# A change to a kernel

A Trainium2 kernel in raw Bass. Each change is traced through the code before it is run; then its result is given, and at the end why.

## The inputs

From the reference program:

~~~python
kernel_name = 'mk_perceiver_d2_seqx_r8_75a08e'
~~~

The reference program's inputs, by name, type and shape:

~~~text
x: float32 [8, 32, 256]
ctx_2048: float32 [8, 512, 256]
mask_BxS2_bk0: bool [8, 512]
L0_xattn_ln_w: float32 [256]
L0_xattn_ln_b: float32 [256]
L0_xattn_wq: float32 [2048, 256]
L0_xattn_wq_scale: float32 []
L0_xattn_q_in_scale: float32 [256]
L0_xattn_wqx: float32 [2048, 256]
L0_xattn_wqx_scale: float32 []
L0_xattn_qx_in_scale: float32 [256]
L0_xattn_wk: float32 [1024, 256]
L0_xattn_wk_scale: float32 []
L0_xattn_k_in_scale: float32 [256]
L0_xattn_wv: float32 [1024, 256]
L0_xattn_wv_scale: float32 []
L0_xattn_v_in_scale: float32 [256]
L0_xattn_w_kv_x: float32 [2048, 256]
L0_xattn_qln_w: float32 [128]
L0_xattn_qln_b: float32 [128]
L0_xattn_kln_w: float32 [128]
L0_xattn_kln_b: float32 [128]
L0_xattn_qxln_w: float32 [128]
L0_xattn_qxln_b: float32 [128]
L0_xattn_kxln_w: float32 [128]
L0_xattn_kxln_b: float32 [128]
L0_xattn_wproj: float32 [256, 4096]
L0_xattn_proj_w_scale: float32 []
L0_xattn_proj_in_scale: float32 []
L0_xattn_proj_smooth: float32 [4096]
L0_attn_Wxproj: float32 [129, 256]
L0_attn_Winproj: float32 [64, 256]
L0_attn_Woutproj: float32 [256, 64]
L0_attn_conv_w: float32 [256, 1, 4]
L0_attn_conv_b: float32 [256]
L0_attn_A_log: float32 [64]
L0_attn_D: float32 [256]
L0_ffn_Wr: float32 [256, 8]
L0_ffn_Wg: float32 [8, 256, 256]
L0_ffn_Wu: float32 [8, 256, 256]
L0_ffn_Wd: float32 [8, 256, 256]
L1_attn_Wq: float32 [256, 256]
L1_attn_Wk: float32 [256, 64]
L1_attn_Wv: float32 [256, 64]
L1_attn_Wo: float32 [256, 256]
L1_ffn_lut: float32 [16]
L1_ffn_gate_idx: int32 [688, 256]
L1_ffn_up_idx: int32 [688, 256]
L1_ffn_down_idx: int32 [256, 688]
~~~

## The kernel

This version passes the check below. Parts that the changes do not touch are left out, as marked.

~~~python
from contextlib import ExitStack
import concourse.bass as bass
from concourse import mybir
fp32 = mybir.dt.float32
fp32r = mybir.dt.float32r
bf16 = mybir.dt.bfloat16
u16 = mybir.dt.uint16
u8 = mybir.dt.uint8
i32 = mybir.dt.int32
ALU = mybir.AluOpType
ACT = mybir.ActivationFunctionType
AX = mybir.AxisListType.X
DS = bass.DynSlice
B, S, C, NK = 8, 32, 256, 512
T = B * S
TT, CT, KT = T // 128, C // 128, NK // 128
# ... lines 17 to 24 left out
INTER, IPAD = 688, 768
IT = IPAD // 128
LUTN = 16
NLUT = 3 * CT * IPAD
# ... lines 29 to 32 left out
for _name, _w in [("ln_w", CT), ("ln_b", CT), ("in_scale", 4 * CT), ("qln_w", 1), ("qln_b", 1), ("kln_w", 1),
                  ("kln_b", 1), ("qxln_w", 1), ("qxln_b", 1), ("kxln_w", 1), ("kxln_b", 1), ("smooth", 2 * NH),
                  ("conv_w", 4 * CT), ("conv_b", CT), ("ssm_d", CT), ("w_scale", 4), ("proj_w_scale", 1),
                  ("proj_in_scale", 1), ("lut", LUTN), ("a_log", 1)]:
    COL[_name] = slice(_n, _n + _w)
# ... lines 38 to 40 left out
for _name, _w in [("ident", 128), ("ones", 128), ("center", 128), ("mixed", S), ("cos", S), ("sin", S), ("iota", LUTN)]:
    CONST[_name] = slice(_n, _n + _w)
# ... lines 43 to 45 left out
WORDS = [
# ... lines 47 to 61 left out
    ("lutw", NLUT, LOOP, LATE, "xs"), ("luttmp", 3 * CT * IPAD, LOOP, LATE),
    ("idx", NLUT // 4, LOOP, LATE), ("low_bit", NLUT // 4, LOOP, LATE),
    ("keysT", CT * B * NK, TAIL, LATE), ("mask", 2 * TT * NK, TAIL, LATE),
    ("h", TT * C, TAIL, LATE), ("hT", CT * T, TAIL, LATE), ("maskraw", TT * NK // 4, TAIL, TAIL),
# ... lines 66 to 68 left out
    ("ffn", 2 * IT * T, LATE, LATE), ("rot", 2 * 512 + 2 * 2 * 128 + 2 * 256 + 2 * C, LATE, LATE),
# ... lines 70 to 96 left out
def build(nc, io, out):
    ctx = ExitStack()
    with ctx:
# ... lines 100 to 111 left out
        PS = ctx.enter_context(nc.psum_tensor("PS", [128, 4096], fp32))
# ... lines 113 to 127 left out
        def bank(n, *dims):
            v = PS[:, n * 512:(n + 1) * 512]
            if len(dims) == 2:
                return v[:, 0:dims[0] * dims[1]].rearrange("p (a b) -> p a b", a=dims[0])
            if len(dims) == 3:
                return v[:, 0:dims[0] * dims[1] * dims[2]].rearrange("p (a b c) -> p a b c", a=dims[0], b=dims[1])
            return v
# ... lines 135 to 155 left out
        lut_gap = small(LUTN // 2)
# ... lines 157 to 167 left out
        h, hT = buf("h", TT, C), buf("hT", CT, T)
# ... lines 169 to 199 left out
        lut_added = [sem("lut_added0"), sem("lut_added1"), sem("lut_added2")]
# ... lines 201 to 217 left out
        def stats(dve, step, n, srcs, k):
            for i, src in enumerate(srcs):
# ... lines 220 to 275 left out
        idx = buf("idx", 3, CT * IPAD, dtype=u8)
        lutt = buf("luttmp", 3, CT * IPAD)
        low_bit = buf("low_bit", 3, CT * IPAD, dtype=u8)
        idx_raw = buf("luttmp", 3, CT * IPAD, dtype=i32)
        lutw = buf("lutw", 3, CT * IPAD)
# ... lines 281 to 292 left out
        def keep_clock(n, nb):
            for _ in range(n):
                nc.tensor.matmul(bank(nb), busy[:, 0:128], busy, start=True, stop=True)
        def loop_pe(pe, turn, mix_core, scores_core):
# ... lines 297 to 380 left out
            def project_core(parts):
# ... lines 382 to 384 left out
                for part in parts:
                    pe.wait_ge(catc_ready, part + 1)
                    for i in range(4 * part, 4 * part + 4):
                        for j in range(TT):
                            last = nc.tensor.matmul(o[:, j, :], catc[:, i, j * 128:j * 128 + 128], wpc[:, i, :],
                                                    start=i == 0 and j == 0, stop=i == NH - 1, skip_group_check=True)
# ... lines 391 to 534 left out
        def leaf(act, k, m):
# ... lines 536 to 539 left out
            else:
                act.wait_ge(lut_added[m], 16 * (k - 1))
            nc.scalar.activation(lutt[:, m, :], low_bit[:, m, :], ACT.Identity, scale=lut_gap[:, k:k + 1],
                                 bias=col("lut", 2 * k)).then_inc(lut_leaf, 1)
        def term(dve, k, m):
            dve.wait_ge(lut_leaf, 3 * k + m + 1)
            nc.vector.scalar_tensor_tensor(lutt[:, m, :] if k else lutw[:, m, :], idx[:, m, :], float(2 * k),
                                           lutt[:, m, :], ALU.is_equal, ALU.mult).then_inc(lut_term, 1)
        def add_terms(pool, k):
            for m in range(3):
                pool.wait_ge(lut_term, 3 * k + m + 1)
                pool.dma_start(lutw[:, m, :], lutt[:, m, :], accum_op=ALU.add).then_inc(lut_added[m], 16)
# ... lines 552 to 566 left out
        def loop_dve(dve, self_step, quantize_core):
# ... lines 568 to 682 left out
            def quantize_values(p, hf):
                heads = slice(8 * hf, 8 * hf + 8)
# ... lines 685 to 732 left out
            quantize_heads(6, 4, slice(0, NH))
            dve.wait_ge(pctx, 16)
            for hf in range(2):
                heads = slice(8 * hf, 8 * hf + 8)
# ... lines 737 to 739 left out
            for hf in range(2):
                dve.wait_ge(v_full, 8 + hf)
                quantize_heads(7, 7 if hf else 3, slice(8 * hf, 8 * hf + 8))
# ... lines 743 to 747 left out
            nc.vector.memset(nt[:, 29:30], 0.0).then_inc(loop_over, 1)
        keysT_all, keys_all = buf("keysT", CT, B, NK), buf("keys", B, KT, C)
        o_ = [0]
        def ssm(*dims):
            n = 1
            for d in dims:
                n *= d
            view = buf("moe", *dims, skip=o_[0])
            o_[0] += n
            return view
        w_ssm, w_ssmo = buf("ssmw", CT, 4 * SSM), buf("ssmw", C, skip=4 * CT * SSM)[0:SSM, :]
        hpad, xc, diagD = buf("hpad", CT, B, S + 3), ssm(CT, T), ssm(CT, 128)
        sx, sy, sz, su, sa = (ssm(T)[0:SSM, :] for _ in range(5))
        wr = buf("ssmw", CT, NE, skip=4 * CT * SSM + C)
        assert o_[0] <= 2 * 2 * CT * T, o_
        wgu = [buf(name, 2, CT * C, skip=2 * k * CT * C) for name in ("gu_a", "gu_b") for k in range(2)]
        wdn = buf("down", NE, CT * C)
        wgu_lo = [buf(name, 2, CT * C, skip=2 * k * CT * C, dtype=fp32r) for name in ("gu_a", "gu_b") for k in range(2)]
        wgu_hi = [buf("gu_hi", 2, CT * C, skip=2 * k * CT * C, dtype=fp32r) for k in range(2)]
        hT_hi, hT_lo = buf("hT_hi", CT, T, dtype=fp32r), buf("hT_lo", CT, T, dtype=fp32r)
        hT_hi_ready, hT_split, gu_hi_ready, gu_split = (sem(n) for n in (
            "hT_hi_ready", "hT_split", "gu_hi_ready", "gu_split"))
        sg = [buf("moe", CT, T, skip=2 * k * CT * T) for k in range(2)]
        am = [buf("moe", CT, T, skip=(2 * k + 1) * CT * T) for k in range(2)]
        mask = buf("mask", TT, NK)
        negm = buf("mask", TT, NK, skip=TT * NK)
        mask_u8 = buf("maskraw", TT, NK, dtype=u8)
        mask_raw = buf("maskraw", TT, NK // 4, dtype=i32)
        pr = buf("probs", TT, NK)
        pT = buf("probs", TT, KT * 128, skip=TT * NK)
        r_ = [0]
        def rot(*dims):
            n = 1
            for d in dims:
                n *= d
            view = buf("rot", *dims, skip=r_[0])
            r_[0] += n
            return view
        wq_r, wk_r, wv_r, wo_r = rot(CT, 512), rot(2 * CT, 128), rot(CT, 256), rot(2, C)
        qr = buf("rotact", 4, T)
        kr, kt2 = buf("rotact", T, skip=2048), buf("rotact", T, skip=2304)
        vr = buf("rotact", TT, 256, skip=2560)
        rs_ = buf("probs", 32, 32)
        rp_ = buf("rotact", 32, 32, skip=3072)
        oT = buf("probs", 2, T, skip=1024)
        sgf, hm = buf("ffn", IT, T), buf("ffn", IT, T, skip=IT * T)
        ld_w = {n: sem("ld_" + n) for n in ("ssm", "keysT", "keys", "mask", "rot")}
        ld_e, ld_down = [sem(f"ld_experts{n}") for n in range(4)], sem("ld_down")
        x_ready, turned, hT_ready, diag_d, hpad_zero = (sem(n) for n in (
            "x_ready", "turned", "hT_ready", "diag_d", "hpad_zero"))
        ssm_p, conv_ready, ssm_x, soft_in, soft_out, decay, hm_ready, ssm_out_full = (sem(n) for n in (
            "ssm_p", "conv_ready", "ssm_x", "soft_in", "soft_out", "decay", "hm_ready", "ssm_out_full"))
        route_full, gap_ready, gap_exp, gu_full, silu_ready, act_ready, down_full, moe_added = (sem(n) for n in (
            "route_full", "gap_ready", "gap_exp", "gu_full", "silu_ready", "act_ready", "down_full", "moe_added"))
        mask_ready, sc_full, sc_shift, sc_exp, pt_full, pt_ready, read_full = (sem(n) for n in (
            "mask_ready", "sc_full", "sc_shift", "sc_exp", "pt_full", "pt_ready", "read_full"))
        qkv_full, rot_ready, v_ready, rsc_full, rsc_shift, rsc_exp, rp_ready, rmix_full, oT_ready, wo_full = (
            sem(n) for n in ("qkv_full", "rot_ready", "v_ready", "rsc_full", "rsc_shift", "rsc_exp", "rp_ready",
                             "rmix_full", "oT_ready", "wo_full"))
        ffn_full, ffn_silu, ffn_ready, ffn_out, stored = (sem(n) for n in (
            "ffn_full", "ffn_silu", "ffn_ready", "ffn_out", "stored"))
        oT_ready_act, pt_ready_act = sem("oT_ready_act"), sem("pt_ready_act")
        XC = {"proj": 1, "ssm": 3, "moe": 5, "read": 7, "rot": 9, "ffn": 11}
        ITEMS = [(e, (0, 1)) for e in range(NE - 2)] + [(e, (j,)) for j in range(TT) for e in (NE - 2, NE - 1)]
        def tokens(halves):
            return slice(128 * halves[0], 128 * halves[-1] + 128)
        def same_place(n):
# ... lines 815 to 825 stand in the diff
            sp.dma_start(w_ssm, io["ssm_in"]).then_inc(ld_w["ssm"], 16)
            sp.dma_start(w_ssmo, io["ssm_out"]).then_inc(ld_w["ssm"], 16)
            sp.dma_start(wr, io["router"]).then_inc(ld_w["ssm"], 16)
            sp.wait_ge(kx_full, 64)
            for e in range(4):
                sp.dma_start(wgu[e], io["gate_up"][e]).then_inc(ld_e[e], 16)
            sp.wait_ge(st_full, 32)
            sp.dma_start(wdn, io["down"]).then_inc(ld_down, 16)
            sp.wait_ge(loop_over, 3)
            for j in range(TT):
                for b4 in range(4):
                    sp.dma_start(mask_raw[32 * b4:32 * b4 + 32, j, :],
                                 io["mask"][4 * j + b4:4 * j + b4 + 1, :].broadcast_to([32, NK // 4])).then_inc(ld_w["mask"], 16)
            sp.wait_ge(proj_out, 2)
            for b in range(B):
                sp.dma_start(keysT_all[:, :, b, :], io["ctxT"][b]).then_inc(ld_w["keysT"], 16)
            for b in range(4):
                sp.dma_start(keys_all[:, b, :, :], io["ctx"][b]).then_inc(ld_w["keys"], 16)
            for e in range(4, NE):
                sp.wait_ge(gu_full, 2 * (e - 4) + 2)
                sp.dma_start(wgu[e - 4], io["gate_up"][e]).then_inc(ld_e[e - 4], 16)
                sp.dma_start(keys_all[:, e, :, :], io["ctx"][e]).then_inc(ld_w["keys"], 16)
            sp.wait_ge(x_ready, XC["moe"] + 1)
            sp.dma_start(wq_r, io["wq_rot"]).then_inc(ld_w["rot"], 16)
            sp.dma_start(wk_r.rearrange("p (a c) n -> p a c n", a=2), io["wk_rot"]).then_inc(ld_w["rot"], 16)
            sp.dma_start(wv_r, io["wv_rot"]).then_inc(ld_w["rot"], 16)
            sp.dma_start(wo_r, io["wo_rot"]).then_inc(ld_w["rot"], 16)
            for j in range(TT):
                sp.wait_ge(x_ready, XC["ffn"] + j)
                sp.dma_start(out[:, j, :], x[:, j, :]).then_inc(stored, 16)
            sp.wait_ge(stored, 16 * TT)
        def tail_pe(pe):
            def turn_half(k, j):
                pe.wait_ge(ln_done, 2 * k + j)
                for c in range(CT):
                    last = nc.tensor.transpose(bank(TURNED[k, j], CT, 128)[:, c, :], h[:, j, c * 128:c * 128 + 128], ident)
                last.then_inc(turned, 1)
            def ssm_inputs(j):
                pe.wait_ge(hT_ready, 1 + j)
                for i in (2, 0, 1):
                    o = bank(SSM_IN[j][i // 2])[0:SSM, (i % 2) * 128:(i % 2) * 128 + 128]
                    for c in range(CT):
                        last = nc.tensor.matmul(o, w_ssm[:, c, i * SSM:(i + 1) * SSM],
                                                hpad[:, c, 4 * j:4 * j + 4, 3:S + 3], start=c == 0, stop=c == CT - 1)
                    if i != 0:
                        last.then_inc(ssm_p, 1)
            def ssm_states(j):
                t = slice(128 * j, 128 * j + 128)
                pe.wait_ge(conv_ready, 1 + j)
                for c in range(CT):
                    last = nc.tensor.matmul(bank(SSM_X[j])[0:SSM, 0:128], w_ssm[:, c, 3 * SSM:4 * SSM], xc[:, c, t],
                                            start=c == 0, stop=c == CT - 1)
                last.then_inc(ssm_x, 1)
                for c in range(CT):
                    nc.tensor.matmul(bank(SSM_OUT[j])[:, c * 128:c * 128 + 128], xc[:, c, t], diagD[:, c, :],
                                     start=c == 0, stop=False, skip_group_check=True)
            def ssm_outputs(j):
                pe.wait_ge(hm_ready, 1 + j)
                nc.tensor.matmul(bank(SSM_OUT[j])[:, 0:C], sz[:, j * 128:j * 128 + 128], w_ssmo, start=False, stop=True,
                                 skip_group_check=True).then_inc(ssm_out_full, 1)
            def route(j):
                pe.wait_ge(hT_ready, 3 + j)
                for c in range(CT):
                    last = nc.tensor.matmul(bank(5, TT, NE)[:, j, :], hT[:, c, j * 128:j * 128 + 128], wr[:, c, :],
                                            start=c == 0, stop=c == CT - 1)
                last.then_inc(route_full, 1)
            keep_clock(4, 2)
            turn_half(1, 0)
# ... lines 894 to 896 left out
            keep_clock(3, 4)
            turn_half(1, 1)
# ... lines 899 to 902 left out
            keep_clock(4, 4)
            ssm_outputs(1)
            keep_clock(6, 4)
            turn_half(2, 0)
            turn_half(2, 1)
            route(0)
            route(1)
            def gate_up(n):
# ... lines 911 to 919 left out
                for i in range(2):
                    o = bank(gate_bank(n) + i, CT, T)
                    for m in range(CT):
                        for c in range(CT):
                            w = slice(c * C + m * 128, c * C + m * 128 + 128)
                            if not split:
                                last = nc.tensor.matmul(o[:, m, t], wgu[e % 4][:, i, w], hT[:, c, t], start=c == 0,
# ... lines 927 to 960 left out
            def read_scores(j):
                pe.wait_ge(hT_ready, 5 + j)
                for c in range(CT):
                    for b in range(4 * j, 4 * j + 4):
                        q0 = 32 * (b % 4)
                        last = nc.tensor.matmul(bank(SCORED[j])[q0:q0 + 32, :], hT[:, c, b * S:b * S + S], keysT_all[:, c, b, :],
                                                start=c == 0, stop=c == CT - 1, skip_group_check=True)
# ... lines 968 to 973 left out
            def read_mix(j):
                pe.wait_ge(pt_ready_act, j + 1)
                for t in range(KT):
                    for b in range(4 * j, 4 * j + 4):
                        q0 = 32 * (b % 4)
                        last = nc.tensor.matmul(bank(READ[j])[q0:q0 + 32, 0:C], pT[:, j, t * 128 + q0:t * 128 + q0 + 32],
                                                keys_all[:, b, t, :], start=t == 0, stop=t == KT - 1,
                                                skip_group_check=True)
                last.then_inc(read_full, 1)
            turn_half(3, 0)
            pe.wait_ge(ld_w["keysT"], 16 * B)
            read_scores(0)
            turn_half(3, 1)
            read_scores(1)
            turn_probs(0)
            pe.wait_ge(ld_w["keys"], 16 * B)
            pe.wait_ge(moe_added, 11)
            read_mix(0)
            turn_probs(1)
            read_mix(1)
            def rotary_inputs(j):
                t = slice(128 * j, 128 * j + 128)
                pe.wait_ge(hT_ready, 7 + j)
                for a in range(2):
                    for c in range(CT):
                        last = nc.tensor.matmul(bank(KEYED[j], 4, 128)[:, a, :], wk_r[:, a * CT + c, :], hT[:, c, t],
                                                start=c == 0, stop=c == CT - 1)
                last.then_inc(qkv_full, 1)
                for a in range(4):
                    for c in range(CT):
                        last = nc.tensor.matmul(bank(ASKED[j], 4, 128)[:, a, :], wq_r[:, c, a * 128:(a + 1) * 128],
                                                hT[:, c, t], start=c == 0, stop=c == CT - 1)
                last.then_inc(qkv_full, 1)
                for c in range(CT):
                    last = nc.tensor.matmul(bank(VALUED[j])[:, 0:256], hT[:, c, t], wv_r[:, c, :],
                                            start=c == 0, stop=c == CT - 1)
                last.then_inc(qkv_full, 1)
            def rotary_scores(j):
                pe.wait_ge(rot_ready, j + 1)
                if j:
                    pe.wait_ge(rsc_shift, 1)
                for g in range(4):
                    for b in range(4 * j, 4 * j + 4):
                        q0 = 32 * (b % 4)
                        last = nc.tensor.matmul(bank(4 + g)[q0:q0 + 32, 0:128],
                                                kr[32 * g:32 * g + 32, b * S:b * S + S],
                                                qr[32 * g:32 * g + 32, :, b * S:b * S + S], start=True, stop=True)
                last.then_inc(rsc_full, 1)
            def rotary_mix(j):
                rpv = rs_.rearrange("p (j g h a) q -> p g j a h q", g=4, j=TT, h=2)
                pe.wait_ge(v_ready, TT)
                pe.wait_ge(rp_ready, j + 1)
                for b4 in range(4):
                    q0 = 32 * b4
                    for g in range(4):
                        for a in range(2):
                            last = nc.tensor.matmul(bank(MIXED[j][b4])[32 * g:32 * g + 32, 0:64],
                                                    vr[q0:q0 + 32, j, 128 * a + 32 * g:128 * a + 32 * g + 32],
                                                    rpv[q0:q0 + 32, g, j, a], start=a == 0, stop=a == 1)
                last.then_inc(rmix_full, 1)
            def rotary_out(j):
                pe.wait_ge(oT_ready_act, j + 1)
                for h2 in range(2):
                    last = nc.tensor.matmul(bank(PROJECTED[j])[:, 0:C], oT[:, h2, j * 128:j * 128 + 128], wo_r[:, h2, :],
                                            start=h2 == 0, stop=h2 == 1)
                last.then_inc(wo_full, 1)
            turn_half(4, 0)
            pe.wait_ge(sc_shift, 2)
            pe.wait_ge(ld_w["rot"], 64)
            rotary_inputs(0)
            turn_half(4, 1)
# ... lines 1045 to 1085 stand in the diff
                last = nc.scalar.activation(diagD[:, c, :], ident, ACT.Copy, scale=col("ssm_d", c))
            last.then_inc(diag_d, 1)
            def half_rstd(k, j):
                act.wait_ge(ln_var, 2 * k + 6 + j)
                step(nc.scalar.activation(rs0[:, j:j + 1], mv[:, j, 1:2], ACT.Ln, bias=eps))
                nc.scalar.activation(rs0[:, j:j + 1], rs0[:, j:j + 1], ACT.Exp, scale=-0.5).then_inc(ln_rstd, 1)
            def pad_half(j):
                act.wait_ge(turned, 1 + j)
                act.wait_ge(hpad_zero, 1)
                nc.scalar.activation(hpad[:, :, 4 * j:4 * j + 4, 3:S + 3],
                                     bank(TURNED[1, j], CT, 4, S), ACT.Copy).then_inc(hT_ready, 1)
            def softplus(j):
                t = slice(128 * j, 128 * j + 128)
                act.wait_ge(ssm_p, 2 * j + 1)
                step(nc.scalar.activation(sy[:, t], bank(SSM_IN[j][1])[0:SSM, 0:128], ACT.Abs))
                step(nc.scalar.activation(sy[:, t], sy[:, t], ACT.Exp, scale=-1.0))
                nc.scalar.activation(sy[:, t], sy[:, t], ACT.Ln, bias=ones[0:SSM, 0:1]).then_inc(soft_out, 1)
            def decays(j):
                t = slice(128 * j, 128 * j + 128)
                act.wait_ge(soft_in, 1 + j)
                nc.scalar.activation(sa[:, t], sx[:, t], ACT.Exp, scale=negA[0:SSM, :]).then_inc(decay, 1)
            step(nc.scalar.activation(negA[0:SSM, :], col("a_log")[0:SSM, :], ACT.Exp))
            step(nc.scalar.activation(negA[0:SSM, :], negA[0:SSM, :], ACT.Copy, scale=-1.0))
            half_rstd(1, 0)
            pad_half(0)
            half_rstd(1, 1)
            softplus(0)
            decays(0)
            pad_half(1)
            softplus(1)
            decays(1)
            def hi_of_experts(e):
                act.wait_ge(ld_e[e % 4], 16 * (e // 4 + 1))
                if e > 1:
                    act.wait_ge(gu_full, 2 * e - 2)
                nc.scalar.activation(wgu_hi[e % 2], wgu[e % 4], ACT.Copy).then_inc(gu_hi_ready, 1)
            half_rstd(2, 0)
            hi_of_experts(0)
            half_rstd(2, 1)
            hi_of_experts(1)
            act.wait_ge(hT_ready, 4)
            nc.scalar.activation(hT_hi, hT, ACT.Copy).then_inc(hT_hi_ready, 1)
            act.wait_ge(gap_ready, 1)
            nc.scalar.activation(gate2[:, 0, :], gate2[:, 1, :], ACT.Exp).then_inc(gap_exp, 1)
            def silu(n):
                k, t = n % 2, tokens(ITEMS[n][1])
                act.wait_ge(gu_full, 2 * n + 1)
                if n > 1:
                    act.wait_ge(act_ready, same_place(n) + 1)
                nc.scalar.activation(sg[k][:, :, t], bank(gate_bank(n), CT, T)[:, :, t], ACT.Silu).then_inc(silu_ready, 1)
            nc.scalar.preload_act_table(ACT.Silu)
            for n in range(len(ITEMS)):
                silu(n)
                if n + 2 < NE - 2:
                    hi_of_experts(n + 2)
                if 1 <= n <= 3:
                    leaf(act, LUTN // 2 - 1, n - 1)
            nc.scalar.preload_act_table_set("natural_log_exp_and_others")
            def read_exponentials(j):
                act.wait_ge(sc_shift, j + 1)
                nc.scalar.activation(pr[:, j, :], pr[:, j, :], ACT.Exp, bias=amax[:, j:j + 1],
                                     accum_out=asum[:, j:j + 1]).then_inc(sc_exp, 1)
            def copy_probs(j):
                act.wait_ge(pt_full, j + 1)
                nc.scalar.activation(pT[:, j, :], bank(PROBED[j]), ACT.Copy).then_inc(pt_ready_act, 1)
            def copy_values(j):
                act.wait_ge(qkv_full, 3 * j + 3)
                nc.scalar.activation(vr[:, j, :], bank(VALUED[j])[:, 0:256], ACT.Copy).then_inc(v_ready, 1)
            def rotary_exponentials(j):
                act.wait_ge(rsc_shift, j + 1)
                r = rs_[:, 16 * j:16 * j + 16, :]
                nc.scalar.activation(r, r, ACT.Exp, scale=0.25).then_inc(rsc_exp, 1)
            def turn_heads(j):
                act.wait_ge(rmix_full, j + 1)
                for b4 in range(4):
                    last = nc.scalar.copy(oT[:, :, 128 * j + 32 * b4:128 * j + 32 * b4 + 32], bank(MIXED[j][b4], 8, 2, S)[:, 0])
                last.then_inc(oT_ready_act, 1)
            half_rstd(3, 0)
            half_rstd(3, 1)
            read_exponentials(0)
            copy_probs(0)
            read_exponentials(1)
            copy_probs(1)
            half_rstd(4, 0)
            half_rstd(4, 1)
# ... lines 1171 to 1188 stand in the diff
            pool.wait_ge(proj_out, 2)
            pool.wait_ge(gu_full, 3)
            step(nc.gpsimd.tensor_copy(mask, mask_u8))
            nc.gpsimd.tensor_scalar(negm, mask, -1.0, 1e30, ALU.add, ALU.mult).then_inc(mask_ready, 1)
            add_terms(pool, LUT_STEPS + 1)
        def tail_dve(dve, step):
            def half_stats(k, j):
                dve.wait_ge(x_ready, 2 * k - 1 + j)
                step(nc.vector.bn_stats(st[:, j, :], x[:, j, :]))
                nc.vector.bn_aggr(mv[:, j, :], st[:, j, :]).then_inc(ln_var, 1)
                dve.wait_ge(ln_var, 2 * k + 6 + j)
                step(nc.vector.tensor_scalar(var[:, j:j + 1], mv[:, j, 1:2], EPS, None, ALU.add))
            def half_normal(k, j):
                dve.wait_ge(ln_rstd, 2 * k + 6 + j)
                newton(dve, step, rs[:, j:j + 1], rs0[:, j:j + 1], var[:, j:j + 1], nt[:, j:j + 1])
                nc.vector.tensor_scalar(h[:, j, :], x[:, j, :], mv[:, j, 0:1], rs[:, j:j + 1], ALU.subtract, ALU.mult)\
                    .then_inc(ln_done, 1)
            def read_half(k, j):
                dve.wait_ge(turned, 2 * k - 1 + j)
                nc.vector.tensor_copy(hT[:, :, 128 * j:128 * j + 128], bank(TURNED[k, j], CT, 128)).then_inc(hT_ready, 1)
            nc.vector.memset(hpad[:, :, :, 0:3], 0.0).then_inc(hpad_zero, 1)
            xcv = xc.rearrange("p c (b s) -> p c b s", b=B)
            def convolve(j):
                b = slice(4 * j, 4 * j + 4)
                dve.wait_ge(hT_ready, 1 + j)
                for c in range(CT):
                    last = nc.vector.tensor_scalar(xcv[:, c, b], hpad[:, c, b, 0:S], col("conv_w", 4 * c), col("conv_b", c),
                                                   ALU.mult, ALU.add)
                step(last)
                for k in range(1, 4):
                    for c in range(CT):
                        last = nc.vector.scalar_tensor_tensor(xcv[:, c, b], hpad[:, c, b, k:S + k],
                                                              col("conv_w", 4 * c + k), xcv[:, c, b], ALU.mult, ALU.add)
                    if k < 3:
                        step(last)
                last.then_inc(conv_ready, 1)
            def step_sizes(j):
                t = slice(128 * j, 128 * j + 128)
                dve.wait_ge(soft_out, 1 + j)
                nc.vector.scalar_tensor_tensor(sx[:, t], bank(SSM_IN[j][1])[0:SSM, 0:128], 0.0, sy[:, t], ALU.max, ALU.add)\
                    .then_inc(soft_in, 1)
            def scan(j):
                t = slice(128 * j, 128 * j + 128)
                dve.wait_ge(soft_in, 1 + j)
                dve.wait_ge(ssm_p, 2 * j + 2)
                step(nc.vector.tensor_tensor(su[:, t], sx[:, t], bank(SSM_IN[j][0])[0:SSM, 0:128], ALU.mult))
                dve.wait_ge(ssm_x, 1 + j)
                step(nc.vector.tensor_tensor(su[:, t], su[:, t], bank(SSM_X[j])[0:SSM, 0:128], ALU.mult))
                dve.wait_ge(decay, 1 + j)
                step(nc.vector.memset(sa[:, t].rearrange("p (b s) -> p b s", b=4)[:, :, 0:1], 0.0))
                step(nc.vector.tensor_tensor_scan(sy[:, t], sa[:, t], su[:, t], 0.0, ALU.mult, ALU.add))
                nc.vector.tensor_tensor(sz[:, t], sy[:, t], bank(SSM_IN[j][0])[0:SSM, 128:256], ALU.mult).then_inc(hm_ready, 1)
            def add_ssm(j):
                dve.wait_ge(ssm_out_full, 1 + j)
                nc.vector.tensor_tensor(x[:, j, :], x[:, j, :], bank(SSM_OUT[j])[:, 0:C], ALU.add).then_inc(x_ready, 1)
            dve.wait_ge(loop_over, 3)
            half_stats(1, 0)
            half_normal(1, 0)
            dve.wait_ge(proj_out, 2)
            nc.vector.scalar_tensor_tensor(x[:, 1, :], bank(1)[:, 0:C], pscale, x[:, 1, :], ALU.mult, ALU.add)\
                .then_inc(x_ready, 1)
            half_stats(1, 1)
            convolve(0)
            half_normal(1, 1)
            step_sizes(0)
            scan(0)
            convolve(1)
# ... lines 1256 to 1270 left out
            nc.vector.tensor_tensor(hT_lo, hT, hT_hi, ALU.subtract).then_inc(hT_split, 1)
# ... lines 1272 to 1339 left out
            dve.wait_ge(moe_added, 11)
            nc.vector.memset(nt[:, 29:30], 0.0).then_inc(x_ready, 1)
            read_half(3, 0)
            half_stats(3, 1)
            half_normal(3, 1)
            def masked_scores(j):
                dve.wait_ge(sc_full, j + 1)
                step(nc.vector.scalar_tensor_tensor(pr[:, j, :], bank(SCORED[j]), C ** -0.5, negm[:, j, :], ALU.mult, ALU.add))
            def read_maxima(j):
                nc.vector.tensor_reduce(amax[:, j:j + 1], pr[:, j, :], AX, ALU.max, negate=True).then_inc(sc_shift, 1)
            def read_weights(j):
                dve.wait_ge(sc_exp, j + 1)
                step(nc.vector.reciprocal(asum[:, j:j + 1], asum[:, j:j + 1]))
                step(nc.vector.tensor_tensor(asum[:, j:j + 1], asum[:, j:j + 1], attends[:, j:j + 1], ALU.mult))
            def add_read(j):
                dve.wait_ge(read_full, j + 1)
                nc.vector.scalar_tensor_tensor(x[:, j, :], bank(READ[j])[:, 0:C], asum[:, j:j + 1], x[:, j, :],
                                               ALU.mult, ALU.add).then_inc(x_ready, 1)
            masked_scores(0)
            read_half(3, 1)
            read_maxima(0)
            masked_scores(1)
            read_maxima(1)
            read_weights(0)
            add_read(0)
            half_stats(4, 0)
            read_weights(1)
            half_normal(4, 0)
            read_half(4, 0)
            add_read(1)
            half_stats(4, 1)
            half_normal(4, 1)
            def rotate_keys(j):
                t = slice(128 * j, 128 * j + 128)
                dve.wait_ge(qkv_full, 3 * j + 1)
                k1, k2 = (v[:, t].rearrange("p (b s) -> p b s", b=4) for v in (kr, kt2))
                o1, o2 = (bank(KEYED[j], 4, 4, S)[:, a] for a in range(2))
                cos, sin = (const(name).unsqueeze(1).broadcast_to([128, 4, S]) for name in ("cos", "sin"))
                nc.vector.tensor_tensor(k1, o1, cos, ALU.mult)
                step(nc.vector.tensor_tensor(k2, o2, sin, ALU.mult))
                nc.vector.tensor_tensor(kr[:, t], kr[:, t], kt2[:, t], ALU.add)
            def rotate_queries(j):
                t = slice(128 * j, 128 * j + 128)
                mixed = const("mixed").unsqueeze(1).broadcast_to([128, 4, S])
                dve.wait_ge(qkv_full, 3 * j + 2)
                for a in range(4):
                    last = nc.vector.tensor_tensor(qr[:, a, t].rearrange("p (b s) -> p b s", b=4),
                                                   bank(ASKED[j], 4, 4, S)[:, a], mixed, ALU.mult)
                last.then_inc(rot_ready, 1)
            def rotary_shift(j):
                m = slice(16 * j, 16 * j + 16)
                dve.wait_ge(rsc_full, j + 1)
                src = PS[:, 2048:4096].rearrange("p (g q) -> p g q", g=4)[:, :, 0:128]
                step(nc.vector.transpose(rs_[:, m, :].rearrange("p (g a) q -> p g (a q)", g=4), src))
                step(nc.vector.tensor_reduce(amax[:, m], rs_[:, m, :], AX, ALU.max))
                nc.vector.tensor_tensor(rs_[:, m, :], rs_[:, m, :], amax[:, m].unsqueeze(2).broadcast_to([128, 16, 32]),
                                        ALU.subtract).then_inc(rsc_shift, 1)
            def rotary_sums(j):
                m = slice(16 * j, 16 * j + 16)
                dve.wait_ge(rsc_exp, j + 1)
                step(nc.vector.tensor_reduce(asum[:, m], rs_[:, m, :], AX, ALU.add))
                step(nc.vector.reciprocal(asum[:, m], asum[:, m]))
            def rotary_weights(j):
                m = slice(16 * j, 16 * j + 16)
                step(nc.vector.tensor_tensor(rp_[:, m, :], rs_[:, m, :], asum[:, m].unsqueeze(2)
                                             .broadcast_to([128, 16, 32]), ALU.mult))
                nc.vector.transpose(rs_[:, m, :], rp_[:, m, :]).then_inc(rp_ready, 1)
# ... lines 1407 to 1419 stand in the diff
            half_stats(5, 0)
            rotary_sums(1)
            half_normal(5, 0)
            rotary_weights(1)
# ... lines 1424 to 1439 stand in the diff
        block = ctx.enter_context(nc.Block())
        @block.sync
        def _(sp):
            sp.dma_start(x, io["x"]).then_inc(ld_x, 16)
            sp.dma_start(vec, io["vectors"]).then_inc(ld_const, 16)
            sp.dma_start(consts, io["consts"]).then_inc(ld_const, 16)
            sp.dma_start(wch[0], io["chunks"][0]).then_inc(ld_chunk[0], 16)
            sp.dma_start(wkn, io["wk_nat"]).then_inc(ld_wkn, 16)
            sp.dma_start(wkT, io["wkT"]).then_inc(ld_wkT, 16)
            sp.dma_start(wch[1], io["chunks"][1]).then_inc(ld_chunk[1], 16)
            for n in range(2, NCH):
                sp.wait_ge(proj_full, 4 * (n - 1))
                sp.dma_start(wch[n % 2], io["chunks"][n]).then_inc(ld_chunk[n % 2], 16)
                if n == 3:
                    for b in range(2):
                        sp.dma_start(ctxT[b], io["ctxT"][b]).then_inc(ld_ctxT[b], 16)
                        sp.dma_start(keysr[b], io["ctx"][b]).then_inc(ld_ctx[b], 16)
                    sp.dma_start(wvT, io["wvT"]).then_inc(ld_wvT, 16)
            sp.wait_ge(ring_full, RING_AT["scores3"] + 1)
            sp.dma_start(wpc, io["wproj"][:, 0:NH, :]).then_inc(ld_wpc, 16)
            sp.wait_ge(ring_full, RING_AT["mix4"] + 4)
            for m in range(3):
                sp.dma_start(idx_raw[:, m, :], io["idx"][:, m, :]).then_inc(ld_idx[m], 16)
            def load_ctxT(b, k):
                sp.wait_ge(st_full, 4 * b - 4)
                sp.dma_start(ctxT[k], io["ctxT"][DS(b, 1)].rearrange("o p c n -> (o p) c n")).then_inc(ld_ctxT[k], 16)
            def load_ctx(b, k):
                sp.wait_ge(pctx, 2 * b - 2)
                sp.dma_start(keysr[k], io["ctx"][DS(b, 1)].rearrange("o p c n -> (o p) c n")).then_inc(ld_ctx[k], 16)
            load_ctxT(2, 0)
            load_ctxT(3, 1)
            for i in range(1, 3):
                load_ctx(2 * i, 0)
                load_ctxT(2 * i + 2, 0)
                load_ctx(2 * i + 1, 1)
                load_ctxT(2 * i + 3, 1)
                if i == 1:
                    sp.dma_start(wpx, io["wproj"][:, NH:2 * NH, :]).then_inc(ld_wpx, 16)
            load_ctx(6, 0)
            load_ctx(7, 1)
            tail_sync(sp)
        @block.tensor
        def _(pe):
            def ring(name, i=0):
                u = RING_AT[name] + i
                if u >= 4:
                    who = RING_OWNER[u - 4]
                    pe.wait_ge(ring_read[who], reads(who, u - 3))
                return 4 + u % 4
            pe.wait_ge(ld_const, 32)
            keep_clock(14, 0)
            pe.wait_ge(ln_done, 1)
            o = bank(ring("lnT"), CT, T)
            for i in range(4):
                j, c = i // CT, i % CT
                last = nc.tensor.transpose(o[:, c, j * 128:j * 128 + 128], raw[0][:, j, c * 128:c * 128 + 128], ident)
            last.then_inc(ring_full, 4)
            keep_clock(5, 0)
            def project(n):
                pe.wait_ge(xs_ready, SCALED.index(VARIANT[n]) + 1)
                pe.wait_ge(ld_chunk[n % 2], 16 * (n // 2 + 1))
                for q in range(4):
                    j, hf = q // 2, q % 2
                    if n:
                        pe.wait_ge(proj_read, 4 * n - 3 + q)
                    for c in range(CT):
                        last = nc.tensor.matmul(bank(q), xs[:, VARIANT[n], c, j * 128:j * 128 + 128],
# ... lines 1507 to 1583 left out
        def _(act):
            step = Steps(act, act_step)
            nc.scalar.preload_act_table_set("natural_log_exp_and_others")
# ... lines 1587 to 1803 left out
def kernel(**inputs):
# ... lines 1805 to 1822 left out
    cols += [np.broadcast_to(a["L1_ffn_lut"].reshape(1, LUTN), (128, LUTN))]
# ... lines 1824 to 1832 left out
    consts = np.ascontiguousarray(np.concatenate([
        np.eye(128), np.ones((128, 128)), np.eye(128) - 1.0 / D, mixed, cos, sin,
        np.broadcast_to(np.arange(LUTN)[None, :], (128, LUTN))], 1).astype(f32))
# ... lines 1836 to 1848 left out
    pad = np.full((C, IPAD - INTER), LUTN, np.int32)
# ... lines 1850 to 1852 left out
    idx = np.stack([tiles(t).reshape(128, CT * IPAD) for t in idx], 1)
# ... lines 1854 to 1881 left out
~~~

## The check

Each version is built for the chip and then run in the instruction-level simulator with its race detector on. The run must end, and the outputs must be finite and agree with the reference within bounds. A version can fail by a data race, a semaphore race, a deadlock, NaN or inf, wrong values, a read of memory that it has not written, or a refusal by the build. The simulator fills memory that was never written with NaN and refuses most reads of bytes that still belong to an earlier tile.

## Change 1, to the kernel above

~~~diff
--- before.py
+++ after.py
@@ -815,11 +815,11 @@
             return n - 2 if n < 8 else n - 4
         def gate_bank(n):
             return {8: 6, 9: 0}.get(n, 2 * (n % 2))
-        TURNED = {(1, 0): 5, (1, 1): 6, (2, 0): 2, (2, 1): 7, (3, 0): 2, (3, 1): 3, (4, 0): 4, (4, 1): 5, (5, 0): 1, (5, 1): 5}
+        TURNED = {(1, 0): 5, (1, 1): 6, (2, 0): 2, (2, 1): 7, (3, 0): 2, (3, 1): 3, (4, 0): 4, (4, 1): 5, (5, 0): 1, (5, 1): 1}
         SSM_IN, SSM_X, SSM_OUT = ((2, 3), (7, 0)), (4, 1), (5, 6)
         SCORED, PROBED, READ, KEYED, ASKED, VALUED = (6, 7), (0, 1), (2, 3), (6, 1), (7, 2), (0, 3)
         MIXED, PROJECTED = ((0, 1, 2, 3), (4, 5, 6, 7)), (0, 4)
-        HIDDEN, SUMMED = ((2, 3, 6, 7), (0, 1, 4, 5)), (2, 3)
+        HIDDEN, SUMMED = ((2, 3, 6, 7), (0, 4, 2, 3)), (5, 6)
         FFN_PARTS = ((0, 4), (4, 6))
         def tail_sync(sp):
             sp.wait_ge(st_full, 28)
@@ -1045,41 +1045,49 @@
             rotary_scores(0)
             rotary_inputs(1)
             rotary_scores(1)
-            keep_clock(7, 1)
             rotary_mix(0)
             rotary_out(0)
-            keep_clock(7, 2)
+            keep_clock(8, 2)
+            turn_half(5, 0)
+            def ffn_in(j, p, m):
+                t = slice(128 * j, 128 * j + 128)
+                i0, i1 = FFN_PARTS[p]
+                o = bank(HIDDEN[j][2 * p + m], 4, 128)
+                for i in range(i0, i1):
+                    for c in range(CT):
+                        w0 = c * IPAD + i * 128
+                        last = nc.tensor.matmul(o[:, i - i0, :], lutw[:, m, w0:w0 + 128], hT[:, c, t],
+                                                start=c == 0, stop=c == CT - 1)
+                last.then_inc(ffn_full, 1)
+            def ffn_down(j, p):
+                i0, i1 = FFN_PARTS[p]
+                pe.wait_ge(ffn_ready, 2 * j + p + 1)
+                for i in range(i0, i1):
+                    last = nc.tensor.matmul(bank(SUMMED[j])[:, 0:C], hm[:, i, j * 128:j * 128 + 128],
+                                            lutw[:, 2, i * C:(i + 1) * C], start=i == 0, stop=i == IT - 1,
+                                            skip_group_check=True)
+                if p == 1:
+                    last.then_inc(ffn_out, 1)
             rotary_mix(1)
-            def ffn_in(j):
-                t = slice(128 * j, 128 * j + 128)
-                pe.wait_ge(hT_ready, 9 + j)
-                for p, (i0, i1) in enumerate(FFN_PARTS):
-                    for m in range(2):
-                        o = bank(HIDDEN[j][2 * p + m], 4, 128)
-                        for i in range(i0, i1):
-                            for c in range(CT):
-                                w0 = c * IPAD + i * 128
-                                last = nc.tensor.matmul(o[:, i - i0, :], lutw[:, m, w0:w0 + 128], hT[:, c, t],
-                                                        start=c == 0, stop=c == CT - 1)
-                        last.then_inc(ffn_full, 1)
-            def ffn_down(j):
-                for i in range(IT):
-                    if i in (0, 4):
-                        pe.wait_ge(ffn_ready, 2 * j + i // 4 + 1)
-                    last = nc.tensor.matmul(bank(SUMMED[j])[:, 0:C], hm[:, i, j * 128:j * 128 + 128],
-                                            lutw[:, 2, i * C:(i + 1) * C], start=i == 0, stop=i == IT - 1)
-                last.then_inc(ffn_out, 1)
-            turn_half(5, 0)
-            rotary_out(1)
-            pe.wait_ge(rsc_shift, 2)
             for m in range(2):
                 pe.wait_ge(lut_added[m], 16 * (LUTN // 2 - 1))
-            ffn_in(0)
+            pe.wait_ge(hT_ready, 9)
+            ffn_in(0, 0, 0)
+            rotary_out(1)
+            ffn_in(0, 0, 1)
+            ffn_in(0, 1, 0)
+            ffn_in(0, 1, 1)
+            pe.wait_ge(lut_added[2], 16 * (LUTN // 2 - 1))
+            ffn_down(0, 0)
             turn_half(5, 1)
-            ffn_in(1)
-            pe.wait_ge(lut_added[2], 16 * (LUTN // 2 - 1))
-            ffn_down(0)
-            ffn_down(1)
+            ffn_down(0, 1)
+            pe.wait_ge(hT_ready, 10)
+            ffn_in(1, 0, 0)
+            ffn_in(1, 0, 1)
+            ffn_in(1, 1, 0)
+            ffn_in(1, 1, 1)
+            ffn_down(1, 0)
+            ffn_down(1, 1)
         def tail_act(act, step):
             act.wait_ge(loop_over, 3)
             for c in range(CT):
@@ -1171,18 +1179,24 @@
             copy_values(0)
             rotary_exponentials(0)
             copy_values(1)
+            turn_heads(0)
             rotary_exponentials(1)
-            turn_heads(0)
             half_rstd(5, 0)
             turn_heads(1)
+            def ffn_silus(j, p):
+                t = slice(128 * j, 128 * j + 128)
+                i0, i1 = FFN_PARTS[p]
+                act.wait_ge(ffn_full, 4 * j + 2 * p + 1)
+                nc.scalar.activation(sgf[:, i0:i1, t], bank(HIDDEN[j][2 * p], 4, 128)[:, 0:i1 - i0, :], ACT.Silu)\
+                    .then_inc(ffn_silu, 1)
+            nc.scalar.preload_act_table(ACT.Silu)
+            ffn_silus(0, 0)
+            nc.scalar.preload_act_table_set("natural_log_exp_and_others")
             half_rstd(5, 1)
             nc.scalar.preload_act_table(ACT.Silu)
-            for j in range(TT):
-                t = slice(128 * j, 128 * j + 128)
-                for p, (i0, i1) in enumerate(FFN_PARTS):
-                    act.wait_ge(ffn_full, 4 * j + 2 * p + 1)
-                    nc.scalar.activation(sgf[:, i0:i1, t], bank(HIDDEN[j][2 * p], 4, 128)[:, 0:i1 - i0, :], ACT.Silu)\
-                        .then_inc(ffn_silu, 1)
+            ffn_silus(0, 1)
+            ffn_silus(1, 0)
+            ffn_silus(1, 1)
         def tail_pool(pool, step):
             add_terms(pool, LUT_STEPS)
             pool.wait_ge(ld_w["mask"], 16 * B)
@@ -1407,13 +1421,21 @@
             def add_rotary(j):
                 dve.wait_ge(wo_full, j + 1)
                 nc.vector.tensor_tensor(x[:, j, :], x[:, j, :], bank(PROJECTED[j])[:, 0:C], ALU.add).then_inc(x_ready, 1)
+            def ffn_products(j, p):
+                t = slice(128 * j, 128 * j + 128)
+                i0, i1 = FFN_PARTS[p]
+                dve.wait_ge(ffn_silu, 2 * j + p + 1)
+                dve.wait_ge(ffn_full, 4 * j + 2 * p + 2)
+                nc.vector.tensor_tensor(hm[:, i0:i1, t], sgf[:, i0:i1, t],
+                                        bank(HIDDEN[j][2 * p + 1], 4, 128)[:, 0:i1 - i0, :], ALU.mult)\
+                    .then_inc(ffn_ready, 1)
             rotate_keys(0)
             read_half(4, 1)
             rotate_queries(0)
             rotary_shift(0)
             rotate_keys(1)
+            rotary_sums(0)
             rotate_queries(1)
-            rotary_sums(0)
             rotary_weights(0)
             rotary_shift(1)
             add_rotary(0)
@@ -1424,16 +1446,12 @@
             read_half(5, 0)
             add_rotary(1)
             half_stats(5, 1)
+            ffn_products(0, 0)
             half_normal(5, 1)
             read_half(5, 1)
-            for j in range(TT):
-                t = slice(128 * j, 128 * j + 128)
-                for p, (i0, i1) in enumerate(FFN_PARTS):
-                    dve.wait_ge(ffn_silu, 2 * j + p + 1)
-                    dve.wait_ge(ffn_full, 4 * j + 2 * p + 2)
-                    nc.vector.tensor_tensor(hm[:, i0:i1, t], sgf[:, i0:i1, t],
-                                            bank(HIDDEN[j][2 * p + 1], 4, 128)[:, 0:i1 - i0, :], ALU.mult)\
-                        .then_inc(ffn_ready, 1)
+            ffn_products(0, 1)
+            ffn_products(1, 0)
+            ffn_products(1, 1)
             for j in range(TT):
                 dve.wait_ge(ffn_out, j + 1)
                 nc.vector.tensor_tensor(x[:, j, :], x[:, j, :], bank(SUMMED[j])[:, 0:C], ALU.add).then_inc(x_ready, 1)
~~~

### Trace

1. The diff, hunk by hunk.
 - Bank tables: `TURNED[5,1]` 5→1; `HIDDEN[1]` (0,1,4,5)→(0,4,2,3); `SUMMED` (2,3)→(5,6).
 - PE: one `keep_clock(7, 1)` removed, the other becomes `keep_clock(8, 2)`; `turn_half(5, 0)` moves before `rotary_mix(1)`; `ffn_in` and `ffn_down` are split by part; `pe.wait_ge(rsc_shift, 2)` goes; `rotary_out(1)` sits between ffn parts.
 - ACT: `turn_heads(0)` precedes `rotary_exponentials(1)`; `ffn_silus(0, 0)` precedes `half_rstd(5, 1)`; extra table loads.
 - DVE: `ffn_products` becomes a function; `rotary_sums(0)` precedes `rotate_queries(1)`; `ffn_products(0, 0)` precedes `half_normal(5, 1)`.

2. New PE order: rotary_scores(0), rotary_inputs(1), rotary_scores(1), rotary_mix(0), rotary_out(0), keep_clock(8,2), turn_half(5,0), rotary_mix(1), ffn_in(0,0,0), rotary_out(1), ffn_in(0,0,1), ffn_in(0,1,0), ffn_in(0,1,1), ffn_down(0,0), turn_half(5,1), ffn_down(0,1), ffn_in(1,*), ffn_down(1,0), ffn_down(1,1).

3. DVE order: rotate_keys(0), read_half(4,1), rotate_queries(0), rotary_shift(0), rotate_keys(1), rotary_sums(0), rotate_queries(1), rotary_weights(0), rotary_shift(1), add_rotary(0), half_stats(5,0), rotary_sums(1), half_normal(5,0), rotary_weights(1), read_half(5,0), add_rotary(1), half_stats(5,1), ffn_products(0,0), half_normal(5,1), read_half(5,1), the remaining products, final adds.

4. `rotary_mix(0)` writes MIXED[0] = banks 0, 1, 2, 3. Who still reads them? Bank 0 is VALUED[0], bank 3 VALUED[1], both read by `copy_values`; `v_ready, TT` covers both. Bank 1 is KEYED[1] and bank 2 ASKED[1], read by rotate_keys(1) and rotate_queries(1). `rp_ready >= 1` comes from rotary_weights(0), after both on DVE. The removed keep_clock wrote bank 1 before mix; its loss removes a writer.

5. `rotary_scores(1)` waits rot_ready 2 and rsc_shift 1, and writes banks 4..7. ASKED[0] = 7 and KEYED[0] = 6 were consumed under rot_ready 1. Does moving rotary_sums(0) form a cycle? It waits for rsc_exp 1, from ACT's rotary_exponentials(0), which needs rsc_shift 1, already issued. ACT reaches it after copy_values(0), qkv_full 3: issued. No cycle. `rotary_sums(0)` ends in `step`, and rotary_weights(0) reads asum later; `step` is the same-engine wait form, so asum is complete.

6. ACT: copy_values(1) waits qkv_full 6, from PE rotary_inputs(1). turn_heads(0) waits rmix_full 1, from rotary_mix(0), which needs v_ready 2 and rp_ready 1, both available before it. rotary_exponentials(1) then waits rsc_shift 2, reached on DVE after rotary_weights(0). PE order has rotary_scores(1) before mix(0). No cycle.

7. `rotary_out(0)` waits oT_ready_act 1 and writes bank 0. Bank 0 mix data was read by turn_heads(0), whose last increment covers four in-order copies. add_rotary(0) reads bank 0. keep_clock(8,2) writes bank 2; its mix data has also been read by turn_heads(0). ScalarE is strict FIFO by the Trainium skill's PSUM page, and the last copy's completion stands for the earlier ones.

8. turn_half(5,0): `pe.wait_ge(ln_done, 10)`, bank 1. Bank 1 was read by turn_heads(0). half_normal(5,0) needs ln_rstd 16, from ACT half_rstd(5,0), placed after rotary_exponentials(1) and before turn_heads(1). On DVE it follows rotary_sums(1), needing rsc_exp 2. PE waits here before mix(1), and neither of those needs mix(1). add_rotary(0) needs rotary_out(0), issued earlier. No cycle.

9. rotary_mix(1) waits rp_ready 2 and writes banks 4..7. Their scores were read by rotary_shift(1), `nc.vector.transpose(..., src)` inside a step, well before rotary_weights(1). The dropped `rsc_shift, 2` wait is implied. Does rotary_weights(1) need read_half(5,0)? No, it precedes it.

10. ffn_in(0,0,0) writes bank 2 (HIDDEN[0][0]) after hT_ready 9, i.e. read_half(5,0). Its count: half k gives 2k-1+j, so (5,0) is 9. Bank 2's last use is keep_clock on PE and turn_heads(0). hT halves: writing hT[:,:,0:128] in read_half(5,0) follows rotary_inputs(0) readers, finished before qkv_full counts. lut_added[0] and [1] are waited before it, as the weights need.

11. rotary_out(1) waits oT_ready_act 2 and writes bank 4. turn_heads(1) reads banks 4..7 of mix(1) and does not depend on ffn. add_rotary(1) reads bank 4 on wo_full 2. ffn_in(0,0,1) writes bank 3; turn_heads(0) freed it. ffn_in(0,1,0) writes 6 and ffn_in(0,1,1) writes 7; both held mix(1) data, freed through oT_ready_act 2, waited in rotary_out(1). Good.

12. ACT: ffn_silus(0,0) waits ffn_full 1, from ffn_in(0,0,0), reads bank 2. It precedes half_rstd(5,1), which waits ln_var 17. turn_heads(1) precedes silu and rotary_out(1) comes after ffn_in(0,0,0) on PE. Does ffn_in(0,0,0) depend on half_rstd(5,1)? No cycle. sgf and hm are "ffn", apart from "rot"; lifetimes LATE.

13. DVE: ffn_products(0,0) waits ffn_silu 1 and ffn_full 2; PE gives 2 after rotary_out(1). Reads bank 3, writes hm[:,0:4,0:128], ffn_ready 1. It comes before half_normal(5,1). Then PE ffn_down(0,0) waits ffn_ready 1 and lut_added[2]. The leaf for k=7, printed inside the MoE loop, is before this; Pool add_terms is independent. Next, turn_half(5,1) waits ln_done 11, from half_normal(5,1), needing ln_rstd 17. half_rstd(5,1) follows ffn_silus(0,0): reachable. Nobody needs ffn_down(0,0) first. Good.

14. ffn_down(0,0) writes bank 5, SUMMED[0], with start at i == 0. Bank 5 previously held mix(1), freed. Is the group interrupted? turn_half(5,1) goes to bank 1, ffn_down(0,1) resumes bank 5 with start False. The old TURNED 5 would have cleared its bits; the new value avoids that. The PSUM page says a start clears bits of the whole bank, so no other start may hit bank 5 in between: only bank 1 is written. Does `skip_group_check` exist on this call? Other printed calls use it.

15. turn_half(5,1) overwrites bank 1, whose (5,0) contents were read by read_half(5,0), hT_ready 9 waited. ln_done 11 also follows it. read_half(5,1) waits turned 10 and reads bank 1. Does any PE write to bank 1 follow? HIDDEN[1] has no bank 1. Good.

16. DVE after that: read_half(5,1), then ffn_products(0,1): ffn_silu 2, ffn_full 4. PE ffn_down(0,1) waits ffn_ready 2. ACT ffn_silus(0,1) waits ffn_full 3, after half_rstd(5,1). PE issued all of ffn_in(0,*). hT_ready 10 precedes it on DVE. No cycle.

17. ffn_in(1,0,0) writes bank 0: last read by add_rotary(0) on DVE, before hT_ready 10. ffn_in(1,0,1) writes bank 4: last read by add_rotary(1), also before ffn_products(0,0). ffn_in(1,1,0) writes bank 2: read by ffn_silus(0,0), covered by ffn_ready 1. ffn_in(1,1,1) writes bank 3: read by ffn_products(0,0), covered by ffn_ready 1. All are waited through ffn_down(0,0).

18. ffn_down(1,0) writes bank 6: read by ffn_silus(0,1); ffn_ready 2 follows ffn_silu 2. Final adds read SUMMED[0] = 5 on ffn_out 1, while PE uses 6. ffn_down(1,*) waits ffn_ready 3 and 4, which match the order of products. Silu counts 5 and 7 against ffn_full increments of one per ffn_in agree.

19. ffn_in matmuls use start at c == 0 per i in separate columns; each group closes before the next opens, unchanged in form. Mid-bank collisions: ffn_in(0,0,1) to bank 3 against silu on bank 2 are distinct. ffn_down(0,1) on bank 5 against products on 7: distinct.

20. ACT and DVE side by side: rotary_exponentials(1) reads rs_[:,16:32], while rp_ready 1 data sits in rs_[:,0:16]. half_rstd(5,1) takes rs0 column 1, var column 1 and mv column 1, written by half_stats(5,1) before products; nothing between touches nt or mv. rotary_sums(0) moved early uses asum[:,0:16], while the read block's asum[:,1:2] was consumed by add_read(1). That was followed by half_stats steps and many DVE instructions. amax[:,0:2], a bias of read_exponentials, precedes through sc_exp.

21. oT at "probs" skip 1024 shares room with pT: read_mix readers finished by read_full, ahead of rotary work. turn_heads(0) earlier writes oT columns 0:128; rs_ occupies 0..1023, disjoint. The earliest turn_heads(0) follows rmix_full 1, later than read_mix(1).

22. Weighing: no fault was followed to a failure. The riskiest new access is ffn_down's open group in bank 5 across turn_half(5,1), closed by `(5, 1): 1`. Next is bank 4 in ffn_in(1,0,1), closed by add_rotary(1) preceding read_half(5,1) and `pe.wait_ge(hT_ready, 10)`. The forecast is a pass.

Verdict before the run: it passes the check (chance of passing: 85 in 100).

### Result

The version passed the check. It also gave the right result on a Trainium2 chip.

## Why change 1 passed

A near version failed with a data race:

~~~text
PsumBankConflict: PSUM bank conflict (core 0): Activation READ(PS) and the earlier PE WRITE(PS) both use PSUM bank 1, partitions 0-31, and nothing orders them: the earlier instruction is PE instruction #1612 and engine Activation is only synchronized with PE instructions through #1610.
Prior Instruction I-2049 :  PE Matmult out=[dt.float32@PS_set+512:[[4096, 128], [1, 512]]] in=[dt.bfloat16@consts_dt.float32_set:[[992, 128], [1, 512]], dt.bfloat16@consts_dt.float32_set:[[992, 128], [1, 128]]] start_tensor_calc=True stop_tensor_calc=True tile_size=(128, 128) tile_position=(0, 0) 
[cut]
~~~

From that version to this one:

~~~diff
--- before.py
+++ after.py
@@ -1047,5 +1047,4 @@
             rotary_scores(1)
             rotary_mix(0)
-            keep_clock(2, 1)
             rotary_out(0)
             keep_clock(8, 2)
~~~

`rotary_mix(0)` leaves its results in `MIXED[0]`, banks 0 to 3, and ACT's `turn_heads(0)` copies them out bank by bank. PE may write none of these banks again until those copies are done.

In this version the first PE work after `rotary_mix(0)` is `rotary_out(0)`. It opens with `pe.wait_ge(oT_ready_act, j + 1)`, value 1, which the last of the four copies increments. `keep_clock(8, 2)` on bank 2 and `turn_half(5, 0)` on bank 1 come after that wait.

The near version put `keep_clock(2, 1)` ahead of it. These matmuls wait on nothing and fill bank 1, which is `PS_set+512` with 512 columns in the message. ACT's `act.wait_ge(rmix_full, j + 1)` covers PE only as far as the mix. That likely is #1610, leaving #1612 as the second clock matmul. The activation is not printed; likely it is the `b4 = 1` copy in `turn_heads(0)`.

The rule comes from the message and the Trainium skill's PSUM page: two engines on one bank and quadrant must be ordered.

Elsewhere, bank 5 holds the open `ffn_down` group across `turn_half(5, 1)`. `(5, 1): 1` keeps the transpose out of that bank.

The trace in hindsight. The forecast was right. Step 7 decided it: it placed the `oT_ready_act` wait between the bank reads of `turn_heads(0)` and the following writes to banks 0 and 2. Step 8 did the same for bank 1. Step 14 closed the open group in bank 5. One detail in step 20 is false: `half_rstd(5, 1)` reads `mv` and writes `rs0` itself; it does not touch `var`, which `half_stats` writes and `half_normal` reads, both on DVE. The step's conclusion stands. The pass settles the doubt in step 14 about `skip_group_check`, and it agrees with the absence of a cycle in steps 5, 6, 8, 12 and 16. Step 5 rested on a guess about `step`, whose definition is left out.

To carry over. When clock-keeping matmuls or other unsynchronized PE writes are moved, check that the wait proving the bank's last reader finished stands before them on PE, and not just before the next useful matmul.
